# A change to a kernel

A Trainium2 kernel in Tile. Each change is traced through the code before it is run; then its result is given, and at the end why.

## The inputs

From the reference program:

~~~python
kernel_name = 'mk_seq_postln_d2_jaxref_r8_603be7'
~~~

The reference program's inputs, by name, type and shape:

~~~text
L0_attn_x: float32 [8, 512, 128]
L0_attn_Wq: float32 [128, 16, 64]
L0_attn_Wk: float32 [128, 16, 64]
L0_attn_Wv: float32 [128, 16, 64]
L0_attn_Wo: float32 [16, 64, 128]
L0_attn_proj: float32 [64, 64]
L0_attn_W1: float32 [128, 512]
L0_attn_b1: float32 [512]
L0_attn_W2: float32 [512, 128]
L0_attn_b2: float32 [128]
L0_attn_ln1_g: float32 [128]
L0_attn_ln1_b: float32 [128]
L0_attn_ln2_g: float32 [128]
L0_attn_ln2_b: float32 [128]
L0_ffn_w1: float32 [8, 128, 64]
L0_ffn_b1: float32 [8, 64]
L0_ffn_w2: float32 [8, 64, 128]
L0_ffn_b2: float32 [8, 128]
L0_ffn_centroids: float32 [8, 128]
L0_ffn_w_route: float32 [8, 128]
L1_attn_wq: float32 [128, 128]
L1_attn_bq: float32 [128]
L1_attn_wk: float32 [128, 128]
L1_attn_bk: float32 [128]
L1_attn_wv: float32 [128, 128]
L1_attn_bv: float32 [128]
L1_attn_wo: float32 [128, 128]
L1_attn_bo: float32 [128]
L1_ffn_gate_w: float32 [8, 128]
L1_ffn_gate_b: float32 [8]
L1_ffn_w1: float32 [8, 128, 176]
L1_ffn_b1: float32 [8, 176]
L1_ffn_w3: float32 [8, 128, 176]
L1_ffn_b3: float32 [8, 176]
L1_ffn_w2: float32 [8, 176, 128]
L1_ffn_b2: float32 [8, 128]
L1_ffn_sw1: float32 [128, 176]
L1_ffn_sb1: float32 [176]
L1_ffn_sw3: float32 [128, 176]
L1_ffn_sb3: float32 [176]
L1_ffn_sw2: float32 [176, 128]
L1_ffn_sb2: float32 [128]
~~~

## The kernel

This version passes the check below. Parts that the changes do not touch are left out, as marked.

~~~python
import bisect
import math
import sys
import types
from contextlib import ExitStack, contextmanager
import concourse.bass as bass
import concourse.tile as tile
from concourse import mybir
from concourse.masks import make_identity, make_upper_triangular
from concourse._compat import with_exitstack
F32 = mybir.dt.float32
HALF = mybir.dt.float32r
AF = mybir.ActivationFunctionType
ALU = mybir.AluOpType
AX = mybir.AxisListType
PSUM = bass.MemoryType.PSUM
P = 128
B, N, D = 8, 512, 128
NT = N // P
H, M = 16, 64
HM = H * M
FC = 4
E1 = 8
H2, HD2 = 16, 8
V1 = H2 // 2 * 3 * (HD2 + 1)
E2, HF2 = 8, 176
F2 = (E2 + 1) * HF2
FC2 = (F2 + P - 1) // P
HB2 = HF2 - P
TR = 2 * P
GROUPS = ((0, 1, 2, 3, 4), (5,))
SORTED = sum(len(g) for g in GROUPS)
ROWS = [TR if len(g) > 1 else P for g in GROUPS]
SLOTS = [(E2 * N * len(g) + (E2 - 1) * r + 1023) // 1024 * 1024 for g, r in zip(GROUPS, ROWS)]
W_1, W_3, W_R, W_2A, W_2B, W_B2, W_B = 0, 128, 256, 384, 512, 640, 768
NW = W_B + 4
EPS_KERN = 1e-6
SUM_LIMIT = 1e20
DN = 1.0 / math.sqrt(math.sqrt(64.0))
C_B1, C_MB1, C_BQ, C_BQR, C_BK, C_BKR, C_FB1, C_FB3 = 0, 4, 8, 9, 10, 11, 12, 12 + FC2
NCOL = 12 + 2 * FC2
R_G1, R_B1, R_G2, R_B2, R_FB2, R_BV, R_BO, R_GB = (128 * i for i in range(8))
NROW = 7 * 128 + E2
BANK, BANKS = 512, 8
KEPT_X = 4
LANES, TILE = 1 << 24, 4 * BANK
SCRATCH, KEYS_SCRATCH = 37162, 28702
SINGLES = (7, 6, 5, 4, 3, 2, 1, 0)
NEVER = 1e9
HALVES = [(p + 16) % 32 for p in range(32)]
WAITS = mybir.DependencyInfo(mybir.DependencyClass.Sync, mybir.DependencyReason.DATA)
LATER = 8
PERIOD = 40.0
URGENT = {
# ... lines 55 to 76 left out
def at_line(line):
    code = (lambda f, args, kwargs: f(*args, **kwargs)).__code__
    return types.FunctionType(code.replace(co_firstlineno=line), globals())
class Work:
    def __init__(self, engine):
        self.engine, self.calls, self.us, self.lands = engine, [], 0.0, 0.0
        self.before, self.after = set(), []
        self.tiles, self.part = set(), None
        self.outs, self.apart, self.port, self.bytes = 1, None, False, 0
class Schedule:
    HANDOVER = {"PE": 0.25, "DVE": 0.14, "ACT": 0.15, "POOL": 0.11, "SP": 0.12}
    KEPT = {"PE": 0.0, "DVE": 0.12, "ACT": 0.13, "POOL": 0.12, "SP": 0.0}
    REFILL = 0.1
    TWO_PORTS = ("tensor_tensor", "scalar_tensor_tensor", "tensor_scalar", "tensor_copy")
    RATE, DEEP = 400e3, 3.0
    EARLY = {"DVE": 0.3, "POOL": 0.15}
    NAMES = {"tensor": "PE", "vector": "DVE", "scalar": "ACT", "gpsimd": "POOL", "sync": "SP"}
    def __init__(self, tc):
        self.tc, self.works, self.seen = tc, [], {}
        self.psum, self.sizes, self.brief = None, [], []
        self.group, self.issued = None, False
        self.due = PERIOD * B
        self.ends = {}
        self.behind = None
        self.part, self.step = None, 0
        for name in self.NAMES:
            setattr(self, name, Recorder(self, name))
    def begin(self, stage, b):
        self.part, self.step = (stage, b), 0
    def banks(self, n, first, brief=True):
        if self.issued:
            return self.psum[:, first : first + n, :]
        self.sizes.append(n)
        if brief:
            self.brief.append(len(self.sizes) - 1)
        at = (len(self.sizes) - 1) * TILE
        return bass.AP(self.psum.tensor, at, [[LANES, P], [BANK, n], [1, BANK]])
    def settled(self, ap):
        if not isinstance(ap, bass.AP) or ap.space != PSUM:
            return ap
        p, at = divmod(ap.offset, LANES)
        n, at = divmod(at, TILE)
        row = BANKS * BANK
        return bass.AP(
            self.psum.tensor, p * row + self.bank[n] * BANK + at, [[row, ap.ap[0][1]], *ap.ap[1:]]
        )
    def do(self, name, what, outs, ins, us, lands=0.0, apart=None):
        if self.issued:
            return what(*outs, *ins)
        work = Work(self.NAMES[name])
        work.us, work.lands, work.outs, work.apart = us, lands, len(outs), apart
        if lands:
            work.bytes = 4 * min(math.prod(v[0].shape) for v in ((outs,) if len(ins) == 1 else (outs, ins)))
        work.calls.append((name, what, (*outs, *ins), {}, sys._getframe(1).f_lineno))
        self.add(work)
    @contextmanager
    def together(self, us=None):
        if self.issued:
            yield
            return
        self.group = Work(None)
        yield
        work, self.group = self.group, None
        if us is not None:
            work.us = us
        self.add(work)
    def record(self, name, method, args, kwargs):
        if self.issued:
            return getattr(getattr(self.tc.nc, name), method)(*args, **kwargs)
        work = self.group or Work(None)
        work.engine = self.NAMES[name]
        work.calls.append((name, method, args, kwargs, sys._getframe(2).f_lineno))
        if self.group is None:
            self.add(work)
        work.us += self.us(work.engine, method, args, kwargs, work)
        return None
    @staticmethod
    def us(engine, method, args, kwargs, work):
# ... lines 155 to 159 left out
        if engine == "PE":
            n = math.prod(args[0].shape[1:])
            if method == "transpose":
                return 0.11
            return 2 * max(0.1115, n / 1200 + 2.5e-3)
        if engine == "DVE":
            pointed = any(isinstance(a, bass.AP) and a.shape[-1] == 1 for a in args[2:])
            work.port = method in Schedule.TWO_PORTS and all(a.space != PSUM for a in aps)
            return 0.07 + n * 1.03e-3 + (0.06 if pointed or method == "reciprocal" else 0.0)
        if engine == "ACT":
            if any(a is AF.Gelu or a == AF.Gelu for a in args[2:]):
                return 4.5
            each = (kwargs.get(k) for k in ("bias", "scale"))
            return 0.07 + n * 0.83e-3 + 0.1 * sum(isinstance(a, bass.AP) for a in each)
        if method == "tensor_tensor" and args[3] == ALU.pow:
            return 1.0
        work.port = method == "tensor_tensor"
# ... lines 177 to 180 left out
    def tiling(call):
        args = call[2]
        k, m = args[1].shape[0], math.prod(args[1].shape[1:])
        return 32 if k <= 32 else 64 if k <= 64 else P, 32 if m <= 32 else 64 if m <= 64 else P
    @staticmethod
    def place(ap):
        dims = ap.ap
        if ap.space == bass.MemoryType.DRAM:
            last = ap.offset + sum(s * (n - 1) for s, n in dims)
            return ap.tensor.name, 0, 0, ap.offset, last
        row = dims[0][0]
        p, at = divmod(ap.offset, row)
        last = at + sum(s * (n - 1) for s, n in dims[1:])
        if ap.space == PSUM:
            at, last = at // BANK * BANK, last // BANK * BANK + BANK - 1
        return ap.tensor.name, p, p + dims[0][1] - 1, at, last
    def add(self, work):
        me = len(self.works)
        self.works.append(work)
        self.ends[me], work.part = self.due, self.part and (*self.part, self.step)
        if self.behind is not None:
            work.before.add(self.behind)
        for _, _, args, kwargs, _ in work.calls:
            operands = [a for a in (*args, *kwargs.values()) if isinstance(a, bass.AP)]
            for i, ap in enumerate(operands):
                apart = work.apart if ap.space == bass.MemoryType.DRAM else None
                self.depend(me, self.place(ap), i < work.outs, apart)
                if ap.space == PSUM:
                    work.tiles.add(ap.offset % LANES // TILE)
    def depend(self, me, place, writes, apart=None):
        tensor, p0, p1, e0, e1 = place
        kept = []
        for entry in self.seen.get(tensor, ()):
            who, wrote, (q0, q1, f0, f1), other = entry
            over = q0 <= p1 and p0 <= q1 and f0 <= e1 and e0 <= f1
            if apart is not None and apart == other:
                kept.append(entry)
                continue
            if over and (writes or wrote) and who != me:
                self.works[me].before.add(who)
            if not (writes and apart is None and over and p0 <= q0 and q1 <= p1 and e0 <= f0 and f1 <= e1 and who != me):
                kept.append(entry)
        kept.append((me, writes, (p0, p1, e0, e1), apart))
        self.seen[tensor] = kept
    def hold_back(self):
        users = {n: [] for n in self.brief}
        for i, w in enumerate(self.works):
            for n in w.tiles:
                if n in users:
                    users[n].append(i)
        for using in users.values():
            chain, needs = set(), set()
            for i in range(using[0], using[-1] + 1):
                before = self.works[i].before
                if i in using or before & chain:
                    if i in using:
                        needs |= before
                    chain.add(i)
            roots = [i for i in using if not self.works[i].before & chain]
            for i in roots:
                self.works[i].before |= needs - chain
    def order(self):
        self.tilings = [
            (self.tiling(w.calls[0]), self.tiling(w.calls[-1])) if w.engine == "PE" else None for w in self.works
        ]
        urgency = self.latest_alone()
        best = self.forward([
            u + URGENT.get(w.part, 0.0) + URGENT.get((w.part and w.part[0], w.engine), 0.0)
            for u, w in zip(urgency, self.works)
        ])
        self.makespan, self.starts, self.bank = best
        return [i for _, i in self.starts]
    def latest_alone(self):
        works, line, open_ = self.works, [], [len(w.before) for w in self.works]
        ready = [i for i, n in enumerate(open_) if not n]
        while ready:
            line.append(ready.pop())
            for j in works[line[-1]].after:
                open_[j] -= 1
                if not open_[j]:
                    ready.append(j)
        assert len(line) == len(works)
        latest = [0.0] * len(works)
        for i in reversed(line):
            w, end = works[i], self.ends[i]
            for j in w.after:
                end = min(end, latest[j] - self.HANDOVER[w.engine])
            latest[i] = end - max(w.us, w.bytes and 0.3 + w.bytes / self.RATE + w.lands)
        return latest
# ... lines 270 to 279 left out
        open_, at, ready = [len(w.before) for w in works], [0.0] * len(works), {e: [] for e in free}
# ... lines 281 to 372 left out
    def __init__(self, schedule, name):
        self.schedule, self.name = schedule, name
    def __getattr__(self, method):
        return lambda *args, **kwargs: self.schedule.record(self.name, method, args, kwargs)
class Ring:
    def __init__(self, places):
        self.places, self.turn = places, 0
    def next(self):
        self.turn += 1
        return self.places[(self.turn - 1) % len(self.places)]
@with_exitstack
def kernel_body(ctx: ExitStack, tc: tile.TileContext, i: dict, out: bass.AP):
    nc = Schedule(tc)
    mem = ctx.enter_context(tc.tile_pool(name="mem", bufs=1))
    psum = ctx.enter_context(tc.tile_pool(name="psum", bufs=1, space=PSUM))
    def keep(name, shape, dtype=F32):
        return mem.tile(shape, dtype, tag=name, name=name)
    def load(name, shape, src, eng=nc.sync):
        t = keep(name, shape)
        eng.dma_start(t, src)
        return t
    scratch = keep("scratch", [P, SCRATCH])
    top = {"k": 0, "r": 0, "r_early": KEYS_SCRATCH}
    def place(side, *shape):
        n = math.prod(shape)
        at = top[side]
        top[side] += n
        assert top[side] <= (KEYS_SCRATCH if side != "r_early" else SCRATCH), (side, top)
        v = scratch[:, at : at + n]
        if len(shape) == 2:
            v = v.rearrange("p (a b) -> p a b", b=shape[1])
        elif len(shape) == 3:
            v = v.rearrange("p (a b c) -> p a b c", b=shape[1], c=shape[2])
        return v
    nc.psum = psum.tile([P, BANKS, BANK], F32, tag="ps", name="ps")
    def flat(v):
        return v.rearrange("p a b -> p (a b)")
# ... lines 410 to 412 left out
    IN_TURN = [*range(KEPT_X, B), *range(KEPT_X)]
    def x_of(b):
        return x_sb[:, b % KEPT_X]
    def load_x(b):
        nc.sync.dma_start(x_of(b), x_v[b])
# ... lines 418 to 435 left out
    rows = load("rows", [P, NROW], i["rows"].partition_broadcast(P))
# ... lines 437 to 453 left out
    def by_feature(name, width, src):
        t = keep(name, [P, width])
        for g in range(4):
            rows_ = slice(32 * g, 32 * g + 32)
            nc.sync.dma_start(t[rows_], src[rows_].rearrange("(j d) n -> d j n", d=HD2))
        return t
# ... lines 460 to 485 left out
    for n, at in enumerate((R_G1, R_B1)):
# ... lines 487 to 497 left out
    def by_pair(v):
        return v[:, 0 : NT * V1].rearrange("p (t u a e) -> p t u a e", t=NT, a=3, e=HD2 + 1)
# ... lines 500 to 508 left out
    x_d = [tc.dram_tile([n, D], F32, name=f"x_d{g}") for g, n in enumerate(SLOTS)]
# ... lines 510 to 514 left out
    def tiny(lane, shape, name, bufs=2, dtype=F32):
        key = f"{lane}_{name}"
        if key not in smalls:
            smalls[key] = Ring([
                place("k", *shape[1:])[0 : shape[0]] if lane == "k" else keep(f"{key}{n}", shape, dtype)
                for n in range(bufs)
            ])
        return smalls[key].next()
    def transpose4(dst_ps, src):
        with nc.together():
            for t in range(NT):
                nc.tensor.transpose(dst_ps[:, t * P : (t + 1) * P], src[:, t, :], ident)
    def bc_heads(v):
        return v.unsqueeze(2).to_broadcast([P, H, M])
    def hm(v):
        return v.rearrange("p (h m) -> p h m", m=M)
    def keys():
# ... lines 532 to 542 left out
        def fold(dst, wT):
            xp_ps = nc.banks(2, 0)
            for a in range(2):
                with nc.together():
                    for c in range(4):
                        nc.tensor.matmul(
                            xp_ps[:, a, c * P : (c + 1) * P], wT[:, 4 * a + c, :], bd, start=True, stop=True
                        )
            nc.scalar.activation(dst, flat(xp_ps), AF.Copy, scale=DN)
        def tokens(n):
            b = IN_TURN[n]
            if n >= KEPT_X:
                load_x(b)
            xT = xTs.next()
            tp = nc.banks(1, 0)[:, 0, :]
            transpose4(tp, x_of(b))
            nc.scalar.copy(xT, tp)
            nc.sync.dma_start(xT_d[b], xT)
            nc.vector.tensor_reduce(exs[:, b : b + 1], xT, AX.X, ALU.add)
            return xT, eks.next(), tiny("k", [P, NT], "mxt")
# ... lines 563 to 658 left out
        nc.vector.tensor_reduce(nmx, cbs, AX.X, ALU.max, negate=True)
# ... lines 660 to 692 left out
    nc.part, nc.due = None, PERIOD * B
    rings = {}
    def ring(name, n, *shape, side="r"):
        rings[name] = Ring([place(side, *shape) for _ in range(n)])
# ... lines 697 to 703 left out
        ring(name, n, width, side="r_early")
# ... lines 705 to 718 left out
    def tile2(tag, name=None, bufs=None):
        return rings[tag].next()
    def psa(name, lane="b"):
        return nc.banks(2, 4) if lane == "f" else nc.banks(4, 0)
    def psb(name, lane="b", brief=True):
        return nc.banks(1, 6 if lane == "f" else 7, brief)[:, 0, :]
    def tok(v):
        return v.rearrange("p (t d) -> p t d", d=D)
    def row(at, n=D):
        return rows[:, at : at + n].unsqueeze(1).to_broadcast([P, NT, n])
    def moments(lane, src, eps):
        st = tiny(lane, [P, NT, 6], "ln_st", 1)
        mv = tiny(lane, [P, NT, 2], "ln_mv")
        for t in range(NT):
            nc.vector.bn_stats(st[:, t, :], src[:, t, :])
        for t in range(NT):
            nc.vector.bn_aggr(mv[:, t, :], st[:, t, :])
        ve = tiny(lane, [P, NT], "ln_ve")
        nc.vector.tensor_scalar(ve, mv[:, :, 1], eps, None, ALU.add)
        rs = tiny(lane, [P, NT], "ln_rs")
        nc.gpsimd.tensor_tensor(rs, ve, nhalf[:, 0:NT], ALU.pow)
        return mv[:, :, 0], rs
    def layernorm(lane, dst, src, eps):
        mean, rs = moments(lane, src, eps)
        nm = tiny(lane, [P, NT], "ln_nm")
        nc.vector.scalar_tensor_tensor(nm, mean, -1.0, rs, ALU.mult, ALU.mult)
        for t in range(NT):
            nc.scalar.activation(
                dst[:, t, :], src[:, t, :], AF.Identity, bias=nm[:, t : t + 1], scale=rs[:, t : t + 1]
            )
    def to_features(lane, src, name, tag):
        tp = psb(f"tp_{name}", lane)
        transpose4(tp, src)
        d = tile2(tag)
        nc.scalar.copy(d, tp)
        return d
    def over_experts(v, e):
        return v.unsqueeze(2).to_broadcast([P, NT, e])
    def spread(dst, rows_d, first, width):
        at = 0
        while at < dst.shape[0]:
            e = (first + at) // width
            n = min((e + 1) * width - first, dst.shape[0]) - at
            nc.sync.dma_start(dst[at : at + n, :], rows_d[e].partition_broadcast(n))
            at += n
# ... lines 764 to 943 left out
    def head_columns(h, t, second=0):
        at = t * V1 + h // 2 * 3 * (HD2 + 1) + (2 * (h % 2) - second) * (HD2 + 1)
        return slice(at, at + 32)
    def put(to, of):
        tc.nc.sync.dma_start(to, of.unsqueeze(1).to_broadcast([P, 2, N]))
    def get(to, of):
        tc.nc.sync.dma_start(to, of.rearrange("r c n -> r (c n)"))
# ... lines 951 to 986 left out
    def attention_output(dst, xb, at):
        atT = to_features("a", tok(at), "at", "a_t")
        op = psb("aop")
        with nc.together():
            for t in range(NT):
                nc.tensor.matmul(
                    op[:, t * D : (t + 1) * D], atT[:, t * P : (t + 1) * P], aw[:, 3, :], start=True, stop=True
                )
        res = tile2("a_res")
        nc.gpsimd.tensor_tensor(tok(res), xb, row(R_BO), ALU.add)
        nc.vector.tensor_tensor(res, op, res, ALU.add)
        layernorm("a", dst, tok(res), 1e-5)
# ... lines 999 to 1002 left out
        at = tile2("a_o1")
        at5 = at.rearrange("p (t k a d) -> p t k a d", k=2, a=2, d=HD2)
        def combinations(j):
            both = []
            for n, name in ((1, "kx"), (0, "qx")):
                to = quarters[name].next()
                nc.do(
                    "sync", get, (to.bitcast(F32),), (halves_d[b, n].rearrange("(r j) c n -> r j c n", j=4)[:, j],), 0.6, 2.0,
                )
                both.append(to)
            return both
# ... lines 1014 to 1037 left out
            tr = psb("tr")
# ... lines 1039 to 1067 left out
        at = tile2("a_o1")
        def scores(j, qz):
            sc = psa("sc")[:, 0:2, :]
            for a in range(2):
                half = slice(64 * a, 64 * a + 64)
                nc.tensor.matmul(sc[:, a, :], qz[half, j, :], kr[half, :], start=True, stop=True)
            nm = tiny("a", [P, 2], "nm")
            nc.vector.tensor_reduce(nm, sc, AX.X, ALU.max, negate=True)
            pr = tile2("f_eq").rearrange("p (a n) -> p a n", a=2)
            for a in range(2):
                nc.scalar.activation(pr[:, a, :], sc[:, a, :], AF.Exp, bias=nm[:, a : a + 1])
            return pr
# ... lines 1080 to 1101 left out
            tr = psb("tr")
# ... lines 1103 to 1222 left out
    def experts_weights():
        zeros = scratch[:, zeros_at : zeros_at + (E2 + 1) * P]
        nc.gpsimd.memset(zeros, 0.0)
        to = w_d.rearrange("e p c -> p e c")
        low, high = slice(64, 64 + HB2), slice(64 + HB2, P)
        def nothing(rows_, at, width):
            nc.sync.dma_start(
                to[rows_, :, at : at + width],
                zeros[rows_, 0 : (E2 + 1) * width].rearrange("p (e c) -> p e c", c=width),
            )
        for half in (0, 64):
            nothing(slice(0, P), W_R + half + HB2, 64 - HB2)
        for rows_ in (slice(0, 64), high):
            nothing(rows_, W_2B, D)
            nothing(rows_, W_B + 2, 2)
        for n, length in enumerate(SLOTS):
            for c in range(0, length, 8 * P):
                nc.sync.dma_start(
                    x_d[n][c : c + 8 * P].rearrange("(p r) d -> p (r d)", p=P), zeros[:, 0 : 8 * D]
                )
        f1, f3 = (i[n].rearrange("p (e j) -> p e j", j=HF2) for n in ("fw1", "fw3"))
# ... lines 1244 to 1252 left out
        nc.tensor.transpose(lin_ps, cols[:, C_FB1 : C_FB1 + 2 * FC2], ident)
        lin = rings["m_y"].places[0][0 : 2 * FC2, 0:P]
        nc.vector.tensor_copy(lin, lin_ps)
        nc.sync.dma_start(lin_d, lin)
        for n in range(2):
            b_ = lin_d[n * FC2 : (n + 1) * FC2].rearrange("c p -> (c p)")[0:F2].rearrange("(e j) -> j e", j=HF2)
            nc.sync.dma_start(to[:, :, W_B + n : W_B + n + 1], b_[0:P].unsqueeze(2))
            nc.sync.dma_start(to[low, :, W_B + 2 + n : W_B + 3 + n], b_[P:].unsqueeze(2))
        return load("sw", [P, NW], w_d[E2])
    nc.behind = nc.marked
# ... lines 1263 to 1267 left out
    for name, at, n in (
        ("m_gr", feed_forward_at + 3 * FC2 * P, 5), ("m_ta", KEYS_SCRATCH, 4), ("m_tb", KEYS_SCRATCH + 4 * N, 4),
    ):
        assert name != "m_gr" or at + n * N <= feed_forward_end
        rings[name] = Ring([scratch[:, at + N * k : at + N * (k + 1)] for k in range(n)])
    def side_by_side():
        for w, name in ((fw1, "fw1"), (fw3, "fw3")):
            nc.vector.memset(w[:, F2:], 0.0)
            nc.sync.dma_start(w[:, 0:F2], i[name])
        nc.sync.dma_start(fw2, i["fw2"].rearrange("c p d -> p c d"))
        nc.scalar.activation(flat(fw2), flat(fw2), AF.Copy, scale=0.5)
        nc.sync.dma_start(fw2[tail : tail + E2 + 1, FC2 - 1, :], i["fb2"])
    steps = keep("steps", [P, 5 * E2])
    steps_ps = nc.banks(1, 0)[:, 0, 0 : 5 * E2]
    nc.tensor.matmul(steps_ps, ones, above[:, 0 : 5 * E2], start=True, stop=True)
    nc.vector.tensor_copy(steps, steps_ps)
    begins, begin_tiles = {}, {}
    for n, r in sorted({(len(g), r) for g, r in zip(GROUPS, ROWS)}):
        begins[n], begin_tiles[n] = keep(f"begins{n}", [P, E2]), keep(f"begin_tiles{n}", [P, E2])
        nc.vector.tensor_scalar(begins[n], steps[:, 0:E2], float(n * N), None, ALU.mult)
        nc.vector.tensor_scalar(begin_tiles[n], steps[:, 0:E2], float(n * N // r), None, ALU.mult)
    slots = keep("slots", [P, B, 2, NT], mybir.dt.int32)
    gates = keep("gates", [P, B, 2, NT])
    for name in ("m_ua", "m_up"):
        for v in rings[name].places:
            nc.gpsimd.memset(v, 0.0)
    between = keep("between", [1, 1])
    done = {}
    def apart(kind, group, inst, behind=()):
        if (kind, group) not in done:
            for one in behind:
                for name in done.get(one, ()):
                    tc.add_manual_dep(inst.ins, name, WAITS, reason="rows come from any of them")
        done.setdefault((kind, group), []).append(inst.ins.name)
        if kind != "gather":
            key = f"{'slots' if kind == 'scatter' else 'tiles'}{group}"
            tc.declare_no_dep(
                inst.ins, group=key,
                reason="different tokens have different slots, and different tiles different rows",
            )
            tc.add_to_no_dep_group(key, inst.ins)
    def scatter(group):
        def go(rows_d, tokens_, slots_):
            tc.nc.gpsimd.memset(between, 0.0)
            inst = tc.nc.gpsimd.indirect_dma_start(
                out=rows_d, out_offset=bass.IndirectOffsetOnAxis(ap=slots_, axis=0), in_=tokens_, in_offset=None
            )
            apart("scatter", group, inst)
        return go
    def gather(group):
        def go(to, rows_d, slots_):
            inst = tc.nc.gpsimd.indirect_dma_start(
                out=to, out_offset=None, in_=rows_d, in_offset=bass.IndirectOffsetOnAxis(ap=slots_, axis=0)
            )
            apart("gather", group, inst, [("store", group)])
        return go
    def number(at, most):
        return tc.nc.values_load(
            at, engines=[mybir.EngineType.SP], min_val=0, max_val=most,
            skip_runtime_bounds_check_because="made of counts of tokens that add up to no more than the slots",
        )
    def fetch_weights(w, weights, expert):
        e = number(expert, E2 - 1)
        tc.nc.sync.dma_start(w, weights[bass.ds(e, 1)].rearrange("o p c -> (o p) c"))
    def fetch_tokens(group):
        def go(x, rows_d, first):
            r = ROWS[group]
            inst = tc.nc.sync.dma_start(x, rows_d[bass.ds(number(first, SLOTS[group] - r), r)].rearrange("(t p) d -> p t d", p=P))
            apart("fetch", group, inst, [("scatter", group)])
        return go
    def store_tokens(group):
        def go(rows_d, y, first):
            r = ROWS[group]
            apart("store", group, tc.nc.sync.dma_start(rows_d[bass.ds(number(first, SLOTS[group] - r), r)].rearrange("(t p) d -> p t d", p=P), y))
        return go
    def gated(h1, h3, r1, r3, w, u, up):
        low = slice(64, 64 + HB2)
        with nc.together():
            nc.scalar.activation(u[:, 0], h1, AF.Identity, bias=w[:, W_B : W_B + 1])
            nc.scalar.activation(u[low, 1], r1, AF.Identity, bias=w[low, W_B + 2 : W_B + 3])
        nc.vector.scalar_tensor_tensor(up[:, 0], h3, w[:, W_B + 1 : W_B + 2], u[:, 0], ALU.add, ALU.mult)
        nc.vector.scalar_tensor_tensor(
            up[low, 1], r3, w[low, W_B + 3 : W_B + 4], u[low, 1], ALU.add, ALU.mult
        )
        nc.scalar.activation(u, up, AF.Tanh, scale=0.5)
        nc.vector.scalar_tensor_tensor(up, u, 1.0, up, ALU.add, ALU.mult)
    def sort(b, xa, begin, group, rows_d):
        xT, sc, cnt = router(xa)
        taken = tiny("m", [P, NT * E2], "taken", 1)
        nc.vector.tensor_scalar(taken, cnt.rearrange("p t e -> p (t e)"), 1.5, None, ALU.is_lt)
        ps = psb("sp")[:, 0 : 2 * NT * E2]
        with nc.together():
            nc.tensor.matmul(ps[:, 0 : NT * E2], above, taken, start=True, stop=True)
            nc.tensor.matmul(ps[:, NT * E2 :], ones, taken, start=True, stop=True)
        ps = ps.rearrange("p (a t e) -> p a t e", a=2, e=E2)
        base = tiny("m", [P, NT + 1, E2], "base", 1)
        nc.vector.tensor_copy(base[:, 0], begin)
        for t in range(NT):
            nc.vector.tensor_tensor(base[:, t + 1], base[:, t], ps[:, 1, t], ALU.add)
        slot = tiny("m", [P, NT, E2], "slot", 1)
        nc.vector.tensor_tensor(slot, ps[:, 0], base[:, 0:NT], ALU.add)
        picked = tile2("m_t0")[:, 0 : 4 * NT * E2].rearrange("p (k t e) -> p k t e", t=NT, e=E2)
        for k in range(2):
            nc.vector.scalar_tensor_tensor(picked[:, k], cnt, float(k), slot, ALU.is_equal, ALU.mult)
            nc.vector.scalar_tensor_tensor(picked[:, 2 + k], cnt, float(k), sc, ALU.is_equal, ALU.mult)
        two = tiny("m", [P, 4, NT], "two")
        nc.vector.tensor_reduce(two, picked, AX.X, ALU.add)
        nc.vector.tensor_copy(slots[:, b], two[:, 0:2])
        nc.vector.tensor_scalar(gates[:, b], two[:, 2:4], 0.5, None, ALU.mult)
        for t in range(NT):
            for k in range(2):
                nc.do(
                    "gpsimd", scatter(group), (rows_d,), (xa[:, t, :], slots[:, b, k, t : t + 1]),
                    1.31, 3.1, ("slots", group),
                )
        nc.step = 1
        res = tile2("m_res")
        nc.gpsimd.tensor_tensor(
            tok(res), xa, sw[:, W_B2 : W_B2 + D].unsqueeze(1).to_broadcast([P, NT, D]), ALU.add
        )
        hp = nc.banks(2, 0)
        rp = psb("rp")
        with nc.together():
            for to, at in ((hp[:, 0, :], W_1), (rp, W_R), (hp[:, 1, :], W_3)):
                nc.tensor.matmul(to, sw[:, at : at + P], xT, start=True, stop=True)
        both = tile2("m_h")
        u, g = both[:, 0:2], both[:, 2:4]
        nc.gpsimd.memset(g[:, 1], 0.0)
        gated(hp[:, 0, :], hp[:, 1, :], rp[64 : 64 + HB2], rp[0:HB2], sw, u, g)
        yp = psb("yp")
        for t in range(NT):
            with nc.together():
                for a, at in enumerate((W_2A, W_2B)):
                    nc.tensor.matmul(
                        yp[:, t * D : (t + 1) * D], g[:, a, t * P : (t + 1) * P], sw[:, at : at + D],
                        start=(a == 0), stop=(a == 1),
                    )
        nc.vector.scalar_tensor_tensor(res, yp, 0.5, res, ALU.mult, ALU.add)
        nc.sync.dma_start(xs_d[b], res)
        return base[:, NT]
    def tiles(n, end, group, rows_d, weights_of):
        tr = ROWS[group]
        most, each, nt = 2 * N * n // tr + E2 - 1, n * N // tr, tr // P
        left = tiny("m", [P, E2], "left", 1)
        nc.vector.scalar_tensor_tensor(left, end, 1.0 / tr, begin_tiles[n], ALU.mult, ALU.subtract)
        room = tile2("m_t0")
        over = room[:, 0 : E2 * each].rearrange("p (e k) -> p e k", e=E2)
        nc.vector.tensor_tensor(
            over, left.unsqueeze(2).to_broadcast([P, E2, each]),
            steps[:, 0:each].unsqueeze(1).to_broadcast([P, E2, each]), ALU.is_gt,
        )
        count = tiny("m", [P, E2], "count")
        nc.vector.tensor_reduce(count, over, AX.X, ALU.add)
        earlier = tiny("m", [P, E2, E2], "earlier", 1)
        nc.vector.tensor_tensor(
            earlier, tri.rearrange("p (e f) -> p e f", f=E2),
            count.unsqueeze(1).to_broadcast([P, E2, E2]), ALU.mult,
        )
        upto = tiny("m", [P, E2], "upto")
        nc.vector.tensor_reduce(upto, earlier, AX.X, ALU.add)
        nc.vector.tensor_tensor(upto, upto, count, ALU.add)
        room = tile2("m_t0")
        past = room[:, 0 : most * E2].rearrange("p (i e) -> p i e", e=E2)
        nc.vector.tensor_tensor(
            past, upto.unsqueeze(1).to_broadcast([P, most, E2]),
            steps[:, 0:most].unsqueeze(2).to_broadcast([P, most, E2]), ALU.is_le,
        )
        expert = tiny("m", [P, 5 * E2], "expert", 1)[:, 0:most]
        nc.vector.tensor_reduce(expert, past, AX.X, ALU.add)
        nc.vector.tensor_tensor(past, past, count.unsqueeze(1).to_broadcast([P, most, E2]), ALU.mult)
        at = tiny("m", [P, 5 * E2], "at", 1)[:, 0:most]
        nc.vector.tensor_reduce(at, past, AX.X, ALU.add)
        nc.vector.scalar_tensor_tensor(at, at, -1.0, steps[:, 0:most], ALU.mult, ALU.add)
        nc.vector.scalar_tensor_tensor(at, expert, float(each), at, ALU.mult, ALU.add)
        listed = tiny("m", [P, 2, 5 * E2], "listed", 1, mybir.dt.int32)
        nc.vector.tensor_scalar(listed[:, 0, 0:most], expert, float(E2 - 1), None, ALU.min)
        nc.vector.tensor_scalar(listed[:, 1, 0:most], at, float(tr), None, ALU.mult)
        for j in range(most):
            nc.step = j // 4
            which, first = (listed[0:1, k, j : j + 1] for k in range(2))
            w, x = weights_of.next(), tile2("m_x")[:, 0:tr].rearrange("p (t d) -> p t d", d=D)
            nc.do("sync", fetch_weights, (w,), (w_d, which), 0.9, 2.0)
            nc.do("sync", fetch_tokens(group), (x,), (rows_d, first), 0.9, 2.0, ("tiles", group))
            xt = psb("xt")[:, 0:tr]
            with nc.together():
                for a in range(nt):
                    nc.tensor.transpose(xt[:, a * P : (a + 1) * P], x[:, a, :], ident)
            xf = tile2("m_xf")[:, 0:tr]
            nc.vector.tensor_copy(xf, xt)
            hp = nc.banks(2, 0)
            with nc.together():
                for to, c in ((hp[:, 0, 0:tr], W_1), (hp[:, 0, tr : 2 * tr], W_R), (hp[:, 1, 0:tr], W_3)):
                    nc.tensor.matmul(to, w[:, c : c + P], xf, start=True, stop=True)
            u, g = (tile2(n_).rearrange("p (a n) -> p a n", a=2)[:, :, 0:tr] for n_ in ("m_ua", "m_up"))
            rest = hp[:, 0, tr : 2 * tr]
            gated(hp[:, 0, 0:tr], hp[:, 1, 0:tr], rest[64 : 64 + HB2], rest[0:HB2], w, u, g)
            yp = psb("yp")[:, 0:tr].rearrange("p (t d) -> p t d", d=D)
            with nc.together():
                for b in range(nt):
                    for a, c in enumerate((W_2A, W_2B)):
                        nc.tensor.matmul(
                            yp[:, b, :], g[:, a, b * P : (b + 1) * P], w[:, c : c + D],
                            start=(a == 0), stop=(a == 1),
                        )
            y = tile2("m_y")[:, 0:tr].rearrange("p (t d) -> p t d", d=D)
            nc.vector.scalar_tensor_tensor(
                y, w[:, W_B2 : W_B2 + D].unsqueeze(1).to_broadcast([P, nt, D]), 2.0, yp, ALU.mult, ALU.add
            )
            nc.do("sync", store_tokens(group), (rows_d,), (y, first), 0.9, 2.0, ("tiles", group))
    def combine(b, group, rows_d, dst):
        xs = tile2("m_xs")
        nc.sync.dma_start(xs, xs_d[b])
        for k in range(2):
            y = tok(tile2("m_ya"))
            for t in range(NT):
                nc.do("gpsimd", gather(group), (y[:, t, :],), (rows_d, slots[:, b, k, t : t + 1]), 1.25, 3.1)
            for t in range(NT):
                nc.vector.scalar_tensor_tensor(
                    tok(xs)[:, t, :], y[:, t, :], gates[:, b, k, t : t + 1], tok(xs)[:, t, :], ALU.mult, ALU.add
                )
        layernorm("m", tok(xs), tok(xs), 1e-5)
        nc.sync.dma_start(dst, tok(xs))
    def begin(b):
        nc.due = PERIOD * (b + 1)
        nc.begin(0, b)
        if b >= KEPT_X:
            load_x(b)
        xT = tile2("f_xT")
        nc.sync.dma_start(xT, xT_d[b])
        linear_attention_and_ffn(b, xT)
        nc.begin(1, b)
        first_mixture(b)
    waiting = []
    def combine_waiting():
        for n in waiting:
            for c in GROUPS[n]:
                nc.begin(5, c)
                combine(c, n, x_d[n], out_v[c])
        waiting.clear()
    begin(0)
    for b in range(B):
        if b + 1 < B:
            begin(b + 1)
            if b + 1 == B - 1 and SORTED < B:
                nc.begin(6, 0)
                side_by_side()
        nc.due = PERIOD * (b + 1)
        xa = tok(tile2("a_xa"))
        nc.begin(2, b)
        softmax_attention(b, xa)
        nc.begin(3, b)
        if b >= SORTED:
            combine_waiting()
            nc.begin(3, b)
            dense_mixture(xa, out_v[b], nc.gpsimd if b == B - 1 else nc.vector)
            continue
        group = next(n for n, g in enumerate(GROUPS) if b in g)
        length = len(GROUPS[group])
        if b == GROUPS[group][0]:
            end = begins[length]
        end = sort(b, xa, end, group, x_d[group])
        if b == GROUPS[group][-1]:
            combine_waiting()
            nc.due = PERIOD * (b + LATER)
            nc.begin(4, group)
            tiles(length, end, group, x_d[group], rings["m_w"])
            waiting.append(group)
    combine_waiting()
    nok = tiny("a", [P, 1], "nok", 1)
    nc.vector.tensor_reduce(nok, bad, AX.X, ALU.max)
    nok_all = nc.banks(1, 0)[0:1, 0, 0:1]
    nc.tensor.matmul(nok_all, nok, ones[:, 0:1], start=True, stop=True)
    over = tiny("a", [1, 1], "over", 1, mybir.dt.int32)
    nc.vector.tensor_scalar(over, nok_all, float(P), None, ALU.add)
    nc.issue()
    flag = tc.nc.values_load(over[0:1, 0:1], min_val=0, max_val=P)
    with tc.If(flag > 0):
        if SORTED == B:
            side_by_side()
        with tc.For_i(0, B) as b:
            xg = tok(tile2("m_res"))
            nc.sync.dma_start(xg, x1_d[bass.ds(b, 1)].rearrange("o p t d -> (o p) t d"))
            xa = tok(tile2("a_xa"))
            general_attention(xg, xa)
            dense_mixture(xa, out_v[bass.ds(b, 1)].rearrange("o p t d -> (o p) t d"))
def _layout(inputs):
    import numpy as np
    g = {k: np.asarray(v) for k, v in inputs.items()}
    def columns(v):
        n = -(-v.size // P)
        padded = np.zeros(n * P, v.dtype)
        padded[: v.size] = v.reshape(-1)
        return padded.reshape(n, P).T
    def heads_out(w):
        return w.transpose(1, 2, 0).reshape(HM, D)
    half = HD2 // 2
    d = np.arange(D)
    other = (d // HD2) * HD2 + (d % HD2 + half) % HD2
    sign = np.where(d % HD2 < half, -1.0, 1.0).astype(np.float32)
    inv_freq = (np.float32(1.0) / np.float32(10000.0) ** (np.arange(0, HD2, 2, dtype=np.float32) / np.float32(HD2))).astype(np.float32)
# ... lines 1568 to 1570 left out
    def hidden(w, sw):
        return np.concatenate([w.transpose(1, 0, 2).reshape(D, E2 * HF2), sw], axis=1)
# ... lines 1573 to 1576 left out
    arrays = {
# ... lines 1578 to 1596 left out
        "tri": np.tile((np.arange(E2)[None, :] < np.arange(E2)[:, None]).astype(np.float32).reshape(1, -1), (P, 1)),
# ... lines 1598 to 1611 left out
def kernel(**inputs):
# ... lines 1613 to 1617 left out
    aps = {
        k[3:-5]: nc.dram_tensor(k, v.shape, mybir.dt.from_np(v.dtype), kind="ExternalInput").ap()
        for k, v in arrays.items()
    }
    out = nc.dram_tensor("out_0_dram", (B * N, D), F32, kind="ExternalOutput").ap()
# ... lines 1623 to 1627 left out
~~~

## The check

Each version is built for the chip and then run in the instruction-level simulator with its race detector on. The run must end, and the outputs must be finite and agree with the reference within bounds. A version can fail by a data race, a semaphore race, a deadlock, NaN or inf, wrong values, a read of memory that it has not written, or a refusal by the build. The simulator fills memory that was never written with NaN and refuses most reads of bytes that still belong to an earlier tile. Tile gives a tile its slot at its first write; tiles of one tag take their slots in the order in which the code first writes them, while other ready work may be reordered; a deadlock over slots is found when the kernel is built. The race detector takes semaphore waits and drains, with what follows from them, as order. Queue order serves between TensorE's matmuls and transposes, except in the row-tile case below; on another engine it does not order a compute instruction's write after an earlier compute instruction's read, whatever the distance. It also counts as data races, when nothing orders them, two engines on one PSUM bank and 32-partition quadrant, reads included; two matmuls from different row tiles of one tiling mode into one bank and quadrant; and two Pool instructions in which different Q7 cores both read or both write the same 16 partitions, the cores being counted from each operand's start partition. A wait on an engine's compute instruction covers its earlier compute instructions. Most reads of SBUF or PSUM bytes last written under another tensor's name are refused, padding included.

## Change 1, to the kernel above

~~~diff
--- before.py
+++ after.py
@@ -28,10 +28,10 @@
 FC2 = (F2 + P - 1) // P
 HB2 = HF2 - P
 TR = 2 * P
-GROUPS = ((0, 1, 2, 3, 4), (5,))
+GROUPS = ((0, 1, 2, 3, 4, 5),)
+FULL = {3: 9, 5: 8}
 SORTED = sum(len(g) for g in GROUPS)
-ROWS = [TR if len(g) > 1 else P for g in GROUPS]
-SLOTS = [(E2 * N * len(g) + (E2 - 1) * r + 1023) // 1024 * 1024 for g, r in zip(GROUPS, ROWS)]
+SLOTS = [(E2 * N * len(g) + (E2 - 1) * P + 1023) // 1024 * 1024 for g in GROUPS]
 W_1, W_3, W_R, W_2A, W_2B, W_B2, W_B = 0, 128, 256, 384, 512, 640, 768
 NW = W_B + 4
 EPS_KERN = 1e-6
@@ -213,7 +213,7 @@
         for entry in self.seen.get(tensor, ()):
             who, wrote, (q0, q1, f0, f1), other = entry
             over = q0 <= p1 and p0 <= q1 and f0 <= e1 and e0 <= f1
-            if apart is not None and apart == other:
+            if apart is not None and (apart == other or apart[0] == "slots" and other == ("tiles", apart[1])):
                 kept.append(entry)
                 continue
             if over and (writes or wrote) and who != me:
@@ -1281,11 +1281,11 @@
     steps_ps = nc.banks(1, 0)[:, 0, 0 : 5 * E2]
     nc.tensor.matmul(steps_ps, ones, above[:, 0 : 5 * E2], start=True, stop=True)
     nc.vector.tensor_copy(steps, steps_ps)
-    begins, begin_tiles = {}, {}
-    for n, r in sorted({(len(g), r) for g, r in zip(GROUPS, ROWS)}):
-        begins[n], begin_tiles[n] = keep(f"begins{n}", [P, E2]), keep(f"begin_tiles{n}", [P, E2])
+    begins = {}
+    for n in sorted({len(g) for g in GROUPS}):
+        begins[n] = keep(f"begins{n}", [P, E2])
         nc.vector.tensor_scalar(begins[n], steps[:, 0:E2], float(n * N), None, ALU.mult)
-        nc.vector.tensor_scalar(begin_tiles[n], steps[:, 0:E2], float(n * N // r), None, ALU.mult)
+    spent = keep("spent", [P, E2])
     slots = keep("slots", [P, B, 2, NT], mybir.dt.int32)
     gates = keep("gates", [P, B, 2, NT])
     for name in ("m_ua", "m_up"):
@@ -1300,26 +1300,26 @@
                     tc.add_manual_dep(inst.ins, name, WAITS, reason="rows come from any of them")
         done.setdefault((kind, group), []).append(inst.ins.name)
         if kind != "gather":
-            key = f"{'slots' if kind == 'scatter' else 'tiles'}{group}"
+            key = f"rows{group[0]}"
             tc.declare_no_dep(
                 inst.ins, group=key,
-                reason="different tokens have different slots, and different tiles different rows",
+                reason="different tokens have different slots, different tiles different rows, and full tiles no more slots",
             )
             tc.add_to_no_dep_group(key, inst.ins)
-    def scatter(group):
+    def scatter(group, b):
         def go(rows_d, tokens_, slots_):
             tc.nc.gpsimd.memset(between, 0.0)
             inst = tc.nc.gpsimd.indirect_dma_start(
                 out=rows_d, out_offset=bass.IndirectOffsetOnAxis(ap=slots_, axis=0), in_=tokens_, in_offset=None
             )
-            apart("scatter", group, inst)
+            apart("scatter", (group, b), inst)
         return go
     def gather(group):
         def go(to, rows_d, slots_):
             inst = tc.nc.gpsimd.indirect_dma_start(
                 out=to, out_offset=None, in_=rows_d, in_offset=bass.IndirectOffsetOnAxis(ap=slots_, axis=0)
             )
-            apart("gather", group, inst, [("store", group)])
+            apart("gather", (group,), inst, [("store", (group,))])
         return go
     def number(at, most):
         return tc.nc.values_load(
@@ -1329,16 +1329,14 @@
     def fetch_weights(w, weights, expert):
         e = number(expert, E2 - 1)
         tc.nc.sync.dma_start(w, weights[bass.ds(e, 1)].rearrange("o p c -> (o p) c"))
-    def fetch_tokens(group):
+    def fetch_tokens(group, upto, r):
         def go(x, rows_d, first):
-            r = ROWS[group]
             inst = tc.nc.sync.dma_start(x, rows_d[bass.ds(number(first, SLOTS[group] - r), r)].rearrange("(t p) d -> p t d", p=P))
-            apart("fetch", group, inst, [("scatter", group)])
+            apart("fetch", (group, upto, r), inst, [("scatter", (group, b)) for b in GROUPS[group] if b <= upto])
         return go
-    def store_tokens(group):
+    def store_tokens(group, r):
         def go(rows_d, y, first):
-            r = ROWS[group]
-            apart("store", group, tc.nc.sync.dma_start(rows_d[bass.ds(number(first, SLOTS[group] - r), r)].rearrange("(t p) d -> p t d", p=P), y))
+            apart("store", (group,), tc.nc.sync.dma_start(rows_d[bass.ds(number(first, SLOTS[group] - r), r)].rearrange("(t p) d -> p t d", p=P), y))
         return go
     def gated(h1, h3, r1, r3, w, u, up):
         low = slice(64, 64 + HB2)
@@ -1377,7 +1375,7 @@
         for t in range(NT):
             for k in range(2):
                 nc.do(
-                    "gpsimd", scatter(group), (rows_d,), (xa[:, t, :], slots[:, b, k, t : t + 1]),
+                    "gpsimd", scatter(group, b), (rows_d,), (xa[:, t, :], slots[:, b, k, t : t + 1]),
                     1.31, 3.1, ("slots", group),
                 )
         nc.step = 1
@@ -1405,16 +1403,18 @@
         nc.vector.scalar_tensor_tensor(res, yp, 0.5, res, ALU.mult, ALU.add)
         nc.sync.dma_start(xs_d[b], res)
         return base[:, NT]
-    def tiles(n, end, group, rows_d, weights_of):
-        tr = ROWS[group]
-        most, each, nt = 2 * N * n // tr + E2 - 1, n * N // tr, tr // P
+    def tiles(n, end, group, rows_d, weights_of, upto, tr, most):
+        each, nt, whole = n * N // tr, tr // P, tr == TR
         left = tiny("m", [P, E2], "left", 1)
-        nc.vector.scalar_tensor_tensor(left, end, 1.0 / tr, begin_tiles[n], ALU.mult, ALU.subtract)
+        nc.vector.tensor_tensor(left, end, begins[n], ALU.subtract)
+        nc.vector.scalar_tensor_tensor(left, left, 1.0 / tr, spent, ALU.mult, ALU.subtract)
         room = tile2("m_t0")
         over = room[:, 0 : E2 * each].rearrange("p (e k) -> p e k", e=E2)
+        first_step = 1 if whole else 0
         nc.vector.tensor_tensor(
             over, left.unsqueeze(2).to_broadcast([P, E2, each]),
-            steps[:, 0:each].unsqueeze(1).to_broadcast([P, E2, each]), ALU.is_gt,
+            steps[:, first_step : first_step + each].unsqueeze(1).to_broadcast([P, E2, each]),
+            ALU.is_ge if whole else ALU.is_gt,
         )
         count = tiny("m", [P, E2], "count")
         nc.vector.tensor_reduce(count, over, AX.X, ALU.add)
@@ -1423,31 +1423,42 @@
             earlier, tri.rearrange("p (e f) -> p e f", f=E2),
             count.unsqueeze(1).to_broadcast([P, E2, E2]), ALU.mult,
         )
-        upto = tiny("m", [P, E2], "upto")
-        nc.vector.tensor_reduce(upto, earlier, AX.X, ALU.add)
-        nc.vector.tensor_tensor(upto, upto, count, ALU.add)
+        before = tiny("m", [P, E2], "before", 1)
+        nc.vector.tensor_reduce(before, earlier, AX.X, ALU.add)
+        until = tiny("m", [P, E2], "until", 1)
+        nc.vector.tensor_tensor(until, before, count, ALU.add)
+        begun = tiny("m", [P, E2 + 1], "begun", 1)
+        nc.vector.scalar_tensor_tensor(begun[:, 0:E2], steps[:, 0:E2], float(each), spent, ALU.mult, ALU.add)
+        nc.vector.tensor_scalar(begun[:, E2:], steps[:, E2 : E2 + 1], float(each), None, ALU.mult)
+        further = tiny("m", [P, E2], "further", 1)
+        nc.vector.tensor_tensor(further, begun[:, 1:], begun[:, 0:E2], ALU.subtract)
+        nc.vector.tensor_tensor(further, further, count, ALU.subtract)
         room = tile2("m_t0")
         past = room[:, 0 : most * E2].rearrange("p (i e) -> p i e", e=E2)
         nc.vector.tensor_tensor(
-            past, upto.unsqueeze(1).to_broadcast([P, most, E2]),
+            past, until.unsqueeze(1).to_broadcast([P, most, E2]),
             steps[:, 0:most].unsqueeze(2).to_broadcast([P, most, E2]), ALU.is_le,
         )
         expert = tiny("m", [P, 5 * E2], "expert", 1)[:, 0:most]
         nc.vector.tensor_reduce(expert, past, AX.X, ALU.add)
-        nc.vector.tensor_tensor(past, past, count.unsqueeze(1).to_broadcast([P, most, E2]), ALU.mult)
+        nc.vector.tensor_tensor(past, past, further.unsqueeze(1).to_broadcast([P, most, E2]), ALU.mult)
         at = tiny("m", [P, 5 * E2], "at", 1)[:, 0:most]
         nc.vector.tensor_reduce(at, past, AX.X, ALU.add)
-        nc.vector.scalar_tensor_tensor(at, at, -1.0, steps[:, 0:most], ALU.mult, ALU.add)
-        nc.vector.scalar_tensor_tensor(at, expert, float(each), at, ALU.mult, ALU.add)
+        nc.vector.tensor_tensor(at, at, steps[:, 0:most], ALU.add)
+        nc.vector.tensor_scalar(at, at, begun[:, 0:1], None, ALU.add)
         listed = tiny("m", [P, 2, 5 * E2], "listed", 1, mybir.dt.int32)
         nc.vector.tensor_scalar(listed[:, 0, 0:most], expert, float(E2 - 1), None, ALU.min)
         nc.vector.tensor_scalar(listed[:, 1, 0:most], at, float(tr), None, ALU.mult)
+        if whole:
+            nc.vector.tensor_scalar(before, before, -1.0, float(most), ALU.mult, ALU.add)
+            nc.vector.scalar_tensor_tensor(count, before, 0.0, count, ALU.max, ALU.min)
+            nc.vector.tensor_tensor(spent, spent, count, ALU.add)
         for j in range(most):
             nc.step = j // 4
             which, first = (listed[0:1, k, j : j + 1] for k in range(2))
             w, x = weights_of.next(), tile2("m_x")[:, 0:tr].rearrange("p (t d) -> p t d", d=D)
             nc.do("sync", fetch_weights, (w,), (w_d, which), 0.9, 2.0)
-            nc.do("sync", fetch_tokens(group), (x,), (rows_d, first), 0.9, 2.0, ("tiles", group))
+            nc.do("sync", fetch_tokens(group, upto, tr), (x,), (rows_d, first), 0.9, 2.0, ("tiles", group))
             xt = psb("xt")[:, 0:tr]
             with nc.together():
                 for a in range(nt):
@@ -1473,7 +1484,7 @@
             nc.vector.scalar_tensor_tensor(
                 y, w[:, W_B2 : W_B2 + D].unsqueeze(1).to_broadcast([P, nt, D]), 2.0, yp, ALU.mult, ALU.add
             )
-            nc.do("sync", store_tokens(group), (rows_d,), (y, first), 0.9, 2.0, ("tiles", group))
+            nc.do("sync", store_tokens(group, tr), (rows_d,), (y, first), 0.9, 2.0, ("tiles", group))
     def combine(b, group, rows_d, dst):
         xs = tile2("m_xs")
         nc.sync.dma_start(xs, xs_d[b])
@@ -1525,12 +1536,20 @@
         length = len(GROUPS[group])
         if b == GROUPS[group][0]:
             end = begins[length]
+            nc.vector.memset(spent, 0.0)
+            listed_rows = 2 * N * length
         end = sort(b, xa, end, group, x_d[group])
+        nc.due = PERIOD * (b + LATER)
+        if b in FULL:
+            nc.begin(4, group + 10 * b)
+            tiles(length, end, group, x_d[group], rings["m_w"], b, TR, FULL[b])
+            listed_rows -= TR * FULL[b]
         if b == GROUPS[group][-1]:
             combine_waiting()
             nc.due = PERIOD * (b + LATER)
             nc.begin(4, group)
-            tiles(length, end, group, x_d[group], rings["m_w"])
+            nc.vector.tensor_scalar(spent, spent, 2.0, None, ALU.mult)
+            tiles(length, end, group, x_d[group], rings["m_w"], b, P, listed_rows // P + E2 - 1)
             waiting.append(group)
     combine_waiting()
     nok = tiny("a", [P, 1], "nok", 1)
~~~

### Trace

1. The diff, hunk by hunk.
- Constants: one group of six batches, `FULL = {3: 9, 5: 8}`, `ROWS` removed, `SLOTS` padded with `(E2 - 1) * P`; this sizes `x_d[0]`.
- `depend`: a "slots" access also skips entries tagged `("tiles", group)`.
- `begin_tiles` removed, new kept tile `spent` [128, 8].
- `apart`: scatter, fetch and store share one no-dep key `rows{group[0]}`; the `group` part of the `done` keys becomes a tuple.
- `fetch_tokens` waits on scatters of batches `b <= upto`; `store_tokens` takes `r`.
- `tiles`: new arguments `upto, tr, most`; new tiny tiles `before`, `until`, `begun`, `further`; new `at` arithmetic; `spent` update.
- Main loop: `tiles` at b=3 (256 rows, 9 tiles), b=5 (256 rows, 8 tiles), b=5 (128 rows, the rest).

2. Shapes. n=6. `SLOTS` = (8·512·6 + 7·128 + 1023)//1024·1024 = 26495//1024 = 25, so 25600 rows. Each expert owns 3072 rows, and rows 24576 to 25599 are spare. `each` = 12 for tr=256 and 24 for tr=128. `steps` has 40 columns: `steps[:, 1:13]` and `steps[:, 0:24]` fit. `listed_rows` = 6144 − 2304 − 2048 = 1792, so the last `most` = 14 + 7 = 21. `over` takes 192 columns and `past` 168, below the 256 that `past` took before (most 27 gave 216; `over` 80), correction: 216 is the old figure, and 192 and 168 are below it. `begun[:, E2:]` is `steps[:, 8:9]`·each. The new vector operands are SBUF fp32 starting at partition 0. `spent` is written by `nc.vector.memset(spent, 0.0)` at b=0, before its first read at b=3.

3. The `at` formula. `past[j,e]` = (until[e] ≤ j). further[e] = begun[e+1] − begun[e] − count[e]. For tile j in expert E: at = begun[0] + j + Σ_{e<E} further = begun[E] + j − before[E], the right tile. For j ≥ total count: at = begun[8] + j − total, which is 96 + surplus tiles at tr=256 (row 24576 upward).

4. Does a surplus tile stay in bounds? At tr=256 the spare region holds 1024/256 = 4 tiles. At b=3 there are 4·1024 = 4096 rows, 16 tiles' worth; Σ floor(rows_e/256) > 16 − 8, so at least 9. `most` = 9 leaves no surplus, and `spent` sums to exactly 9 through `min(max(most − before, 0), count)`. At b=5: 24 tiles' worth, Σ floor ≥ 17, minus 9 spent ≥ 8 = `most`. No surplus, `spent` sums to 17. In the last call `spent` doubles to 34 units of 128; 48 − 34 = 14 tiles' worth remain, Σ ceil lies in 14..21. The surplus is at most 7 tiles: last row 24576 + 7·128 = 25472 ≤ 25600. The zeroing loop covers `SLOTS` in steps of 1024, 25 trips, so partial and spare tiles read written rows. The values close.

5. Does `listed` (one buffer) get overwritten early? `nc.do` passes `which` and `first` as inputs, so `depend` orders the next call's write after those works in the issue order. Each `values_load` on SP reads it. `issue` and `forward` are left out. The earlier version also rewrote `listed` once, in its second `tiles` call; the new pattern adds one more rewrite of the same form, with Tile tracking the tile's read-then-write.

6. Ordering on `x_d[0]`, what was lost. Before, the keys were `slots0` and `tiles0`, so Tile kept its own dependencies between scatters and fetches or stores. Now `key = f"rows{group[0]}"` removes all of them. What remains are the manual edges: `if (kind, group) not in done:` gives only the first instruction of each key the `WAITS` edges.

7. Fetch after scatter. Key `("fetch", (0, 3, 256))`: the first issued fetch waits on every name in `done[("scatter", (0, b))]`, b ≤ 3. Are all those scatters issued by then? The fetch carries apart `("tiles", 0)`; the new skip needs `apart[0] == "slots"`, so fetches still depend on earlier scatters in the schedule. Later fetches are issued by SP behind that wait; the Trainium skill page "DMA: Bandwidth & Descriptors" states that semaphore waits happen on the issuing sequencer before dispatch. Keys (0,5,256) and (0,5,128) repeat this for b ≤ 5. Closed by `[("scatter", (group, b)) for b in GROUPS[group] if b <= upto]`.

8. Store against scatter. Stores of the b=3 call run alongside scatters of b=4 and 5. They touch only full tiles: `ALU.is_ge` against `steps[1:]` counts tiles wholly below `end`. Later slots start at `end` (`base[:, 0] = begin`), at or above those rows. A store's rows against the earlier scatters into the same rows: store j reads `y`, computed from fetch j, which follows the scatter wait; the chain is semaphores throughout. The rows are disjoint or ordered.

9. Does `end` survive? `end = base[:, NT]` is a single buffer; `tiles` at b=3 reads it, `sort(4)` copies it into `base[:, 0]` and rewrites `base[:, NT]` last. `depend` records the read, so the write stays behind it in issue order, and Tile adds the wait.

10. Fetch against stores of other calls. With no surplus in the first two calls, their tiles are distinct, and `spent` moves later calls past them. In the last call spare tiles 192.. are each distinct. No two tiles share rows.

11. Scatter after zeroing. The zero DMAs are in no no-dep group, so Tile orders scatters, fetches and stores after them as plain writers. Whether Tile's history retains them once grouped writers follow is not printed; scatters of b=0 and 1, whose Pool queue waits for them, precede every fetch through step 7.

12. Gather after stores. `("gather", (0,))` first instance waits on all of `done[("store", (0,))]`; the key matches `apart("store", (group,), ...)`. `gather` carries apart None, so in `depend` it follows all stores and scatters. `combine_waiting()` at b=5 finds `waiting` empty; at b=6 it combines batches 0 to 5. Later gathers follow on the Pool queue.

13. Schedule cycles. Scatters of b=4, 5 get no edges to the fetches and stores of the b=3 call; `URGENT.get` defaults for parts (4, 30) and (4, 50). Space grows by a few small tiles, less `upto`, `begins5`, `begins1` and `begin_tiles`.

14. Forecast. The arithmetic, bounds and waits close. The riskiest new access is a store of the b=3 call in flight with scatters of b=4 and 5; it is closed by `ALU.is_ge if whole`, which lists only full tiles. A data race on `x_d[0]` ranks first among residual risks. A pass is expected.

Verdict before the run: it passes the check (chance of passing: 77 in 100).

### Result

The version failed with a data race.

~~~text
RaceCondition: Single-core race (core 0)
READ(x_d0_111) without proper synchronization with prior op WRITE(x_d0_111) that updates DMASW0_49 to 48, but this READ only waited on DMASW0_49 >= 32. Both are SDMA packets (numbered per (queue, engine) ring, over the whole run, in the order their producers registered them): prior is packet #16 on SWDGE queue 0 (qPoolDynamic) engine 0; current is packets on HWDGE queue of SP (qSPDynamicHW) engines 0,1,2,3,4,5,6,7,8,9,10,11,12,13,14,15 (#259 on engine 0): different DMA queues, and nothing but a waited semaphore orders packets across queues. Remedy: wait the earlier DMA's semaphore before issui [cut]
Prior Instruction I-3789 :  PL DMACopy wait:S[DVE_49]>=938 out=[dt.float32@x_d0_111_set:[[128, 25600], [1, 128]]] in=[dt.float32@scratch_61_set+16400:[[37162, 128], [1, 128]], dt.int32@slots_120_set+16:[[64, 128], [1, 1]], R[Pool_last_index_3787]] queue=qPoolDynamic mode=Copy oob_is_err=True cce_op=AluOpType.bypass single_packet=False ant_dge_precooked=False  update:S[DMASW0_49]+=16
Current Instruction I-4505 :  SP DMACopy wait:S[DMAHW6_49]>=512 out=[dt.float32@scratch_61_set+11536:[[37162, 128], [128, 2], [1, 128]], R64[SP_bcreg0_lo:SP_bcreg0_hi]] in=[dt.float32@x_d0_111_set:R[SP_tmp_9155][[128, 128], [16384, 2], [1, 128]], R64[SP_bcreg0_lo:SP_bcreg0_hi]] queue=qSPDynamicHW mode=Copy oob_is_err=True cce_op=AluOpType.bypass single_packet=False ant_dge_precooked=True  update:S[DMAHW6_49]+=16
~~~

## Trying a fix

The prior write is a scatter: `slots` +16 is b=2, k=0, t=0. It brings DMASW0_49 to 48; the read knew only 32. The read, I-4505, fills two 128-row blocks, so it is a 256-row `fetch_tokens` with `upto` at least 3, which needs that scatter. The message is cut after its remedy begins.

`key = f"rows{group[0]}"` set this off: one group now declares away Tile's own fetch-after-scatter edges. What remains are manual edges, under `if (kind, group) not in done:` on the first fetch only. Likely, edges between members of one group are dropped too. Step 7 closed this too early.

Every fetch needs the edges, and only scatters may ignore tiles. Gathers share the first-only guard, so `apart` is the place.

~~~diff
--- before.py
+++ after.py
@@ -1295,16 +1295,17 @@
     done = {}
     def apart(kind, group, inst, behind=()):
-        if (kind, group) not in done:
-            for one in behind:
-                for name in done.get(one, ()):
-                    tc.add_manual_dep(inst.ins, name, WAITS, reason="rows come from any of them")
         done.setdefault((kind, group), []).append(inst.ins.name)
         if kind != "gather":
-            key = f"rows{group[0]}"
+            every, some = f"rows{group[0]}", f"tiles{group[0]}"
             tc.declare_no_dep(
-                inst.ins, group=key,
+                inst.ins, group=every if kind == "scatter" else some,
                 reason="different tokens have different slots, different tiles different rows, and full tiles no more slots",
             )
-            tc.add_to_no_dep_group(key, inst.ins)
+            tc.add_to_no_dep_group(every, inst.ins)
+            if kind != "scatter":
+                tc.add_to_no_dep_group(some, inst.ins)
+        for one in behind:
+            for name in done.get(one, ()):
+                tc.add_manual_dep(inst.ins, name, WAITS, reason="rows come from any of them")
     def scatter(group, b):
         def go(rows_d, tokens_, slots_):
~~~

Each fetch now carries edges to every scatter up to its batch, and its own group holds no scatter, so neither its place in the queue nor the declaration can remove them. Scatters still ignore fetches and stores. Fetches and stores may also wait for later batches' scatters issued before them; those edges point backwards, so no cycle is expected. The risks are membership in two groups, many more manual edges, and a later race that this one hid. Chance of passing: 71 in 100.

The patched version passed the check.

The run confirms that waits now reach the fetches; the patched version was not run on a chip. It cures the fault but adds order: a fetch or store also waits for scatters of later batches issued before it, giving up part of the overlap. "Every fetch needs the edges" is too strong, since the kernel above passed with manual ones on the first fetch of each key, beside Tile's own edges; nor do "only scatters" ignore tiles. No run tested the edges alone. How Tile treats `declare_no_dep` beside a manual edge is not printed, and the lines that order and issue the works are left out.

## Why change 1 failed

The deciding rule is in the message: only a waited semaphore orders packets across DMA queues. The Trainium skill page "DMA: Bandwidth & Descriptors" agrees.

Before the change the separate keys `slots0` and `tiles0` kept Tile's own edges from scatters to fetches, although only the first fetch had manual ones.

On a chip the fetch could read rows before batch 2's tokens land (not run).

The trace in hindsight. Step 6 saw the loss: the shared key "removes all of them". Step 7 then closed it wrongly with "Later fetches are issued by SP behind that wait". It assumed two things unchecked: that the manual edge survives `declare_no_dep` on the same instruction against a group holding those scatters, and that fetches without an edge stay behind the first. The run of the patched version does not tell which of the two failed, because the patch mends both. Where a wait happens does not show that one exists. "Fetches still depend on earlier scatters in the schedule" concerns `depend`, which fills `before` and creates no semaphore wait.

Step 8 ("the chain is semaphores throughout") and step 11 ("through step 7") fall with it. Step 12 leans on the same unchecked order in "Later gathers follow on the Pool queue", though no race was reported there. Step 14 said that the waits close, which is false for the fetch, and named the store against later scatters as riskiest, not the fetch against earlier ones. The counts in steps 2 to 4 recount correctly, apart from the 256 for the old `past`, which step 2 itself corrects to 216.

To carry over. When a change merges no-dep groups so that a writer and a reader of the same rows on different queues share a key, check that every reader, not only the first, is still issued behind a wait on the writers' semaphores, either its own or one that is sure to stay ahead of it on its queue, or is ordered after the writers by what follows from another engine's wait or a drain. A manual edge between two members of one no-dep group should not be counted as that wait without proof.
